# A change to a kernel

A Trainium2 kernel in Tile for eight cores. Each change is traced through the code before it is run; then its result is given, and at the end why.

## The inputs

From the reference program:

~~~python
kernel_name = 'mk_flamingo_gated_d1_seqx_r8_c07e05'
~~~

The reference program's inputs, by name, type and shape, before any split over the cores:

~~~text
x: bfloat16 [16, 56, 128]
ctx_1024: bfloat16 [16, 1500, 128]
g_xattn: bfloat16 [1]
g_ffn: bfloat16 [1]
L0_xattn_Wq: bfloat16 [128, 128]
L0_xattn_bq: bfloat16 [128]
L0_xattn_Wk: bfloat16 [128, 128]
L0_xattn_bk: bfloat16 [128]
L0_xattn_Wv: bfloat16 [128, 128]
L0_xattn_bv: bfloat16 [128]
L0_xattn_Wo: bfloat16 [128, 128]
L0_xattn_bo: bfloat16 [128]
L0_ffn_W1: bfloat16 [8, 128, 512]
L0_ffn_b1: bfloat16 [8, 512]
L0_ffn_W2: bfloat16 [8, 512, 128]
L0_ffn_b2: bfloat16 [8, 128]
L0_ffn_Wr: bfloat16 [128, 8]
L0_ffn_br: bfloat16 [8]
~~~

## The kernel

This version passes the check below.

~~~python
import ml_dtypes
import numpy as np
import concourse.tile as tile
from concourse import mybir
BF = mybir.dt.bfloat16
F32 = mybir.dt.float32
AF = mybir.ActivationFunctionType
ALU = mybir.AluOpType
AX = mybir.AxisListType
L, D, H, DK, E, HID = 56, 128, 16, 8, 8, 512
NB = 2
T = NB * L
EPS = 1e-5
def input_shard_spec():
    return {
        "x": (("core_a", "core_b", "hbm"), None, None),
        "ctx_1024": (("core_a", "core_b", "hbm"), None, None),
    }
def _spectral_rows():
    freq = np.concatenate([np.arange(29), np.arange(1, 28)])
    is_sin = np.arange(56) >= 29
    weight = np.where((freq == 0) | (freq == 28), 1.0, 2.0)
    return freq, is_sin, weight
def _tables():
    freq, is_sin, weight = _spectral_rows()
    n = np.arange(L)
    ang = 2 * np.pi * np.outer(n, freq) / L
    cos, sin = np.cos(ang), np.sin(ang)
    f1 = np.where(is_sin, -sin, cos)
    f2 = np.where(is_sin, cos, sin)
    fwd = np.zeros((128, 2, 128))
    icorr = np.zeros((128, NB, 2, L))
    sfwd = np.zeros((128, 2, 2, 128))
    iout = np.zeros((128, 2, T))
    edc = np.zeros((128, 128))
    for b in range(NB):
        r = slice(64 * b, 64 * b + 56)
        t = slice(L * b, L * b + L)
        fwd[t, 0, r], fwd[t, 1, r] = f1, f2
        icorr[r, b, 0] = (weight * cos).T / (L * DK)
        icorr[r, b, 1] = -(weight * sin).T / (L * DK)
        iout[r, 0, t] = (weight * cos).T / L
        iout[r, 1, t] = -(weight * sin).T / L
        edc[0, 64 * b] = L
        for j in range(2):
            m = min(32, L - 32 * j)
            sfwd[32 * b : 32 * b + m, j, 0, r] = f1[32 * j : 32 * j + m]
            sfwd[32 * b : 32 * b + m, j, 1, r] = f2[32 * j : 32 * j + m]
    eye = np.eye(128)
    cen = eye - 1.0 / 128
    ones = np.zeros((128, T))
    ones[0] = 1.0
    early = fwd.reshape(128, -1)
    late = np.concatenate(
        [
            icorr.reshape(128, -1),
            sfwd.reshape(128, -1),
            iout.reshape(128, -1),
            cen,
            eye,
            edc,
            ones,
        ],
        axis=1,
    )
    return early.astype(ml_dtypes.bfloat16), late.astype(ml_dtypes.bfloat16)
def kernel(tc: tile.TileContext, ins: dict, outs: list) -> None:
    nc = tc.nc
    out = outs[0]
    early_np, late_np = _tables()
    early_d = nc.inline_tensor(early_np, name="dft_early")
    late_d = nc.inline_tensor(late_np, name="dft_late")
    with (
        tc.sbuf_pool(name="w", bufs=1) as wp,
        tc.sbuf_pool(name="work", bufs=1) as sp,
        tc.psum_pool(name="ps", bufs=1) as pp,
    ):
        x = wp.tile([T, D], BF, name="x")
        ctx = wp.tile([T, D], BF, name="ctx")
        fwd = wp.tile([128, 2, 128], BF, name="fwd")
        late = wp.tile([128, late_np.shape[1]], BF, name="late")
        wq = wp.tile([128, D], BF, name="wq")
        wk = wp.tile([128, D], BF, name="wk")
        wv = wp.tile([128, D], BF, name="wv")
        wob = wp.tile([128, 2, D], BF, name="wob")
        wr = wp.tile([128, E], BF, name="wr")
        rows = wp.tile([128, 3, D], BF, name="rows")
        brow = wp.tile([128, E], BF, name="brow")
        b2row = wp.tile([128, E, D], BF, name="b2row")
        b1 = wp.tile([128, HID], BF, name="b1")
        gts = wp.tile([128, 2], BF, name="gts")
        w1 = wp.tile([128, E, HID], BF, name="w1")
        w2 = wp.tile([128, E, 4, D], BF, name="w2")
        negh = wp.tile([T, 1], F32, name="negh")
        nc.sync.dma_start(out=x[:], in_=ins["x"][:].rearrange("b l d -> (b l) d"))
        for b in range(NB):
            nc.scalar.dma_start(out=ctx[L * b : L * b + L, :], in_=ins["ctx_1024"][b, 0:L, :])
        nc.sync.dma_start(out=fwd[:], in_=early_d[:].rearrange("p (s r) -> p s r", s=2))
        nc.sync.dma_start(out=wk[:], in_=ins["L0_xattn_Wk"][:, :])
        nc.scalar.dma_start(out=wq[:], in_=ins["L0_xattn_Wq"][:, :])
        nc.sync.dma_start(out=late[:], in_=late_d[:, :])
        nc.sync.dma_start(out=wv[:], in_=ins["L0_xattn_Wv"][:, :])
        nc.sync.dma_start(out=wob[:, 0, :], in_=ins["L0_xattn_Wo"][:, :])
        w1v = ins["L0_ffn_W1"][:].rearrange("e d h -> d e h")
        w2v = ins["L0_ffn_W2"][:].rearrange("e (p c) d -> p e c d", c=4)
        for e0 in range(0, E, 4):
            nc.sync.dma_start(out=w1[:, e0 : e0 + 4, :], in_=w1v[:, e0 : e0 + 4, :])
            nc.sync.dma_start(out=w2[:, e0 : e0 + 4], in_=w2v[:, e0 : e0 + 4])
        nc.gpsimd.memset(negh[:], -0.5)
        nc.gpsimd.memset(rows[:], 0.0)
        nc.gpsimd.memset(wob[:, 1, :], 0.0)
        nc.gpsimd.memset(b1[:], 0.0)
        nc.gpsimd.memset(brow[:], 0.0)
        nc.gpsimd.memset(b2row[:], 0.0)
        for i, n in enumerate(("L0_xattn_bq", "L0_xattn_bk", "L0_xattn_bv")):
            nc.gpsimd.dma_start(out=rows[0:1, i, :], in_=ins[n][:].unsqueeze(0))
        nc.gpsimd.dma_start(out=wob[0:1, 1, :], in_=ins["L0_xattn_bo"][:].unsqueeze(0))
        nc.gpsimd.dma_start(out=b1[0:E, :], in_=ins["L0_ffn_b1"][:, :])
        nc.gpsimd.dma_start(out=gts[:, 0:1], in_=ins["g_xattn"][:].unsqueeze(0).to_broadcast([128, 1]))
        nc.gpsimd.dma_start(out=gts[:, 1:2], in_=ins["g_ffn"][:].unsqueeze(0).to_broadcast([128, 1]))
        nc.gpsimd.dma_start(out=wr[:], in_=ins["L0_ffn_Wr"][:, :])
        nc.gpsimd.dma_start(out=brow[0:1, :], in_=ins["L0_ffn_br"][:].unsqueeze(0))
        nc.gpsimd.dma_start(out=b2row[0:1], in_=ins["L0_ffn_b2"][:].unsqueeze(0))
        o = 0
        def cut(width):
            nonlocal o
            o += width
            return late[:, o - width : o]
        icorr = cut(NB * 2 * L).rearrange("p (b c t) -> p b c t", b=NB, c=2)
        sfwd = cut(512).rearrange("p (j s r) -> p j s r", j=2, s=2)
        iout = cut(2 * T).rearrange("p (c t) -> p c t", c=2)
        cen_eye = late[:, o : o + 256]
        cut(128)
        eye = cut(128)
        edc = cut(128)
        ones = cut(T)
        def bank(tag, shape, dtype=F32, bufs=1):
            return pp.tile(shape, dtype, name=tag, tag=tag, bufs=bufs)
        st = sp.tile([T, 6], F32, name="st")
        mv = sp.tile([T, 2], F32, name="mv")
        ve = sp.tile([T, 1], F32, name="ve")
        rstd = sp.tile([T, 1], F32, name="rstd")
        xn = sp.tile([T, D], BF, name="xn")
        nc.vector.bn_stats(out=st[:], in_=x[:])
        nc.vector.bn_aggr(out=mv[:], in_=st[:])
        nc.vector.tensor_scalar(out=ve[:], in0=mv[:, 1:2], scalar1=EPS, scalar2=None, op0=ALU.add)
        nc.gpsimd.tensor_tensor(out=rstd[:], in0=ve[:], in1=negh[:], op=ALU.pow)
        nc.vector.tensor_scalar(
            out=xn[:], in0=x[:], scalar1=mv[:, 0:1], scalar2=rstd[:], op0=ALU.subtract, op1=ALU.mult
        )
        tg = sp.tile([128, 2], F32, name="tg")
        nc.scalar.activation(tg[:], gts[:], AF.Tanh)
        zk_p = bank("h", [128, 256], bufs=4)
        nc.tensor.matmul(zk_p[:], ctx[:], fwd[0:T].rearrange("p s r -> p (s r)"), start=True, stop=True)
        zk = sp.tile([128, 2, 128], BF, name="zk")
        nc.scalar.copy(zk[:].rearrange("p s r -> p (s r)"), zk_p[:])
        kv_p = bank("h", [128, 3, 128], bufs=4)
        for s in range(2):
            nc.tensor.matmul(kv_p[:, s, :], zk[:, s, :], wk[:], start=s == 0, stop=False)
            if s == 0:
                nc.tensor.matmul(kv_p[:, s, :], edc, rows[:, 1, :], start=False, stop=False)
        nc.tensor.matmul(kv_p[:, 2, :], zk[:, 0, :], wv[:], start=False, stop=False)
        nc.tensor.matmul(kv_p[:, 2, :], edc, rows[:, 2, :], start=False, stop=True)
        kv = sp.tile([128, 3, 128], BF, name="kv")
        nc.scalar.copy(kv[:], kv_p[:])
        zq_p = bank("h", [128, 128], bufs=4)
        nc.tensor.matmul(zq_p[:], xn[:], fwd[0:T, 0, :], start=True, stop=True)
        zq = sp.tile([128, 128], BF, name="zq")
        nc.scalar.copy(zq[:], zq_p[:])
        q_p = bank("h", [128, 128], bufs=4)
        nc.tensor.matmul(q_p[:], zq[:], wq[:], start=True, stop=False)
        nc.tensor.matmul(q_p[:], edc, rows[:, 0, :], start=False, stop=True)
        prod = sp.tile([128, 2, H, DK], F32, name="prod")
        nc.vector.tensor_tensor(
            out=prod[:].rearrange("p c h d -> p c (h d)"),
            in0=q_p[:].unsqueeze(1).to_broadcast([128, 2, 128]),
            in1=kv[:, 0:2, :],
            op=ALU.mult,
        )
        ps = sp.tile([128, 2, 32], BF, name="ps")
        nc.gpsimd.memset(ps[:], 0.0)
        with nc.allow_low_precision(reason="bf16 spectrum"):
            nc.vector.tensor_reduce(out=ps[:, :, 0:H], in_=prod[:], op=ALU.add, axis=AX.X)
        corr = bank("s", [64, L], bufs=2)
        for b in range(NB):
            for c in range(2):
                nc.tensor.matmul(
                    corr[32 * b : 32 * b + 32, :], ps[:, c, :], icorr[:, b, c, :], start=c == 0, stop=c == 1
                )
        nmax = sp.tile([64, 1], F32, name="nmax")
        top = sp.tile([64, 8], F32, name="top")
        ex = sp.tile([64, L], F32, name="ex")
        sm = sp.tile([64, L], F32, name="sm")
        ssum = sp.tile([64, 1], F32, name="ssum")
        srec = sp.tile([64, 1], F32, name="srec")
        sn = sp.tile([64, 64], BF, name="sn")
        st_ = sp.tile([128, 2, 32], BF, name="st_")
        nc.gpsimd.memset(sn[:], 0.0)
        nc.gpsimd.memset(st_[:], 0.0)
        nc.vector.tensor_reduce(out=nmax[:], in_=corr[:], op=ALU.max, axis=AX.X, negate=True)
        nc.vector.max(out=top[:], in_=corr[:])
        nc.scalar.activation(ex[:], corr[:], AF.Exp, bias=nmax[:])
        nc.vector.scalar_tensor_tensor(
            out=sm[:], in0=corr[:], scalar=top[:, 3:4], in1=ex[:], op0=ALU.is_ge, op1=ALU.mult, accum_out=ssum[:]
        )
        nc.vector.reciprocal(srec[:], ssum[:])
        nc.vector.tensor_scalar(out=sn[:, 0:L], in0=sm[:], scalar1=srec[:], scalar2=None, op0=ALU.mult)
        nc.vector.transpose(out=st_[0:64].rearrange("p j h -> p (j h)"), in_=sn[:])
        s_p = bank("s", [128, 2, H], bufs=2)
        for s in range(2):
            for j in range(2):
                nc.tensor.matmul(s_p[:, s, :], sfwd[:, j, s, :], st_[:, j, 0:H], start=s + j == 0, stop=s + j == 2)
        pv = sp.tile([128, 2, H, DK], BF, name="pv")
        for c in range(2):
            nc.vector.tensor_tensor(
                out=pv[:, c],
                in0=s_p[:, c].unsqueeze(2).to_broadcast([128, H, DK]),
                in1=kv[:, 2, :].rearrange("p (h d) -> p h d", h=H),
                op=ALU.mult,
            )
        ot_p = bank("s", [128, T], bufs=2)
        for c in range(2):
            nc.tensor.matmul(
                ot_p[:], pv[:, c].rearrange("p h d -> p (h d)"), iout[:, c, :], start=c == 0, stop=c == 1
            )
        ot = sp.tile([128, T], BF, name="ot")
        nc.scalar.activation(ot[:], ot_p[:], AF.Copy, scale=tg[:, 0:1])
        xt_p = bank("h", [128, T], BF, bufs=4)
        nc.tensor.transpose(xt_p[:], x[:], eye[0:T, 0:T])
        xt = sp.tile([128, T], BF, name="xt")
        nc.scalar.copy(xt[:], xt_p[:])
        wom = sp.tile([128, 2], F32, name="wom")
        nc.vector.tensor_reduce(out=wom[:], in_=wob[:], op=ALU.add, axis=AX.X)
        wcat = sp.tile([128, 2, 2, D], BF, name="wcat")
        for i in range(2):
            nc.vector.scalar_tensor_tensor(
                out=wcat[:, i, 0, :],
                in0=wom[:, i : i + 1].to_broadcast([128, D]),
                scalar=-1.0 / D,
                in1=wob[:, i, :],
                op0=ALU.mult,
                op1=ALU.add,
            )
        nc.gpsimd.tensor_copy(wcat[:, :, 1, :], wob[:])
        tgrow = sp.tile([128, T], BF, name="tgrow")
        nc.gpsimd.tensor_scalar(out=tgrow[:], in0=ones, scalar1=tg[:, 0:1], scalar2=None, op0=ALU.mult)
        x1_p = bank("s", [T, 2, D], bufs=2)
        x1f = x1_p[:].rearrange("p s d -> p (s d)")
        nc.tensor.matmul(x1f, xt[:], cen_eye, start=True, stop=False)
        nc.tensor.matmul(x1f, tgrow[:], wcat[:, 1].rearrange("p s d -> p (s d)"), start=False, stop=False)
        nc.tensor.matmul(x1f, ot[:], wcat[:, 0].rearrange("p s d -> p (s d)"), start=False, stop=True)
        x1c = sp.tile([T, D], F32, name="x1c")
        sq = sp.tile([T, D], F32, name="sq")
        ssq = sp.tile([T, 1], F32, name="ssq")
        v2 = sp.tile([T, 1], F32, name="v2")
        r2 = sp.tile([T, 1], F32, name="r2")
        x2n = sp.tile([T, D], BF, name="x2n")
        nc.scalar.activation(sq[:], x1_p[:, 0, :], AF.Square, accum_out=ssq[:])
        nc.vector.tensor_scalar(out=v2[:], in0=ssq[:], scalar1=1.0 / D, scalar2=EPS, op0=ALU.mult, op1=ALU.add)
        nc.gpsimd.tensor_tensor(out=r2[:], in0=v2[:], in1=negh[:], op=ALU.pow)
        nc.vector.tensor_scalar(out=x2n[:], in0=x1_p[:, 0, :], scalar1=r2[:], scalar2=None, op0=ALU.mult)
        acc = sp.tile([T, D], F32, name="acc")
        nc.scalar.copy(acc[:], x1_p[:, 1, :])
        xt2_p = bank("s", [128, T], BF, bufs=2)
        nc.tensor.transpose(xt2_p[:], x2n[:], eye[0:T, 0:T])
        xt2 = sp.tile([128, T], BF, name="xt2")
        nc.vector.tensor_copy(xt2[:], xt2_p[:])
        h_ps = []
        for e in range(E):
            h_p = bank("h", [128, 4, T], bufs=4)
            for c in range(4):
                nc.tensor.matmul(
                    h_p[:, c, :],
                    b1[:].rearrange("p (q c) -> p c q", c=4)[:, c, :],
                    eye[:, e : e + 1].to_broadcast([128, T]),
                    start=c == 0,
                    stop=False,
                )
            h_ps.append(h_p)
        lg = bank("s", [T, E], bufs=2)
        hs = []
        for e in range(E):
            for c in range(4):
                nc.tensor.matmul(
                    h_ps[e][:, c, :],
                    w1[:, e, :].rearrange("p (q c) -> p c q", c=4)[:, c, :],
                    xt2[:],
                    start=False,
                    stop=c == 3,
                )
            if e == 0:
                nc.tensor.matmul(lg[:], xt2[:], wr[:], start=True, stop=False)
                nc.tensor.matmul(lg[:], ones, brow[:], start=False, stop=True)
            h_s = sp.tile([128, 4, T], BF, name="h_s", bufs=3)
            nc.scalar.activation(h_s[:], h_ps[e][:], AF.Gelu)
            hs.append(h_s)
            if e == 0:
                t2 = sp.tile([T, 8], F32, name="t2")
                nmid = sp.tile([T, 1], F32, name="nmid")
                th = sp.tile([T, E], F32, name="th")
                mk = sp.tile([T, E], F32, name="mk")
                u = sp.tile([T, E], F32, name="u")
                us = sp.tile([T, 1], F32, name="us")
                ur = sp.tile([T, 1], F32, name="ur")
                wt = sp.tile([T, E], F32, name="wt")
                nc.vector.max(out=t2[:], in_=lg[:])
                nc.vector.tensor_scalar(
                    out=nmid[:], in0=t2[:, 0:1], scalar1=t2[:, 1:2], scalar2=-0.5, op0=ALU.add, op1=ALU.mult
                )
                nc.scalar.activation(th[:], lg[:], AF.Tanh, bias=nmid[:])
                nc.vector.tensor_scalar(out=mk[:], in0=lg[:], scalar1=t2[:, 1:2], scalar2=None, op0=ALU.is_ge)
                nc.vector.scalar_tensor_tensor(
                    out=u[:], in0=th[:], scalar=1.0, in1=mk[:], op0=ALU.add, op1=ALU.mult, accum_out=us[:]
                )
                nc.vector.reciprocal(ur[:], us[:])
                nc.vector.tensor_scalar(
                    out=wt[:], in0=u[:], scalar1=ur[:], scalar2=tg[0:T, 1:2], op0=ALU.mult, op1=ALU.mult
                )
        mine = sp.tile([128, D], BF, name="mine")
        nc.gpsimd.memset(mine[:], 0.0)
        for e in range(E):
            o_p = bank("o", [T, D], bufs=2)
            dst = o_p[:]
            nc.tensor.matmul(dst, ones, b2row[:, e, :], start=True, stop=False)
            for c in range(4):
                nc.tensor.matmul(dst, hs[e][:, c, :], w2[:, e, c, :], start=False, stop=c == 3)
            nc.vector.scalar_tensor_tensor(
                out=mine[0:T, :] if e == E - 1 else acc[:],
                in0=dst,
                scalar=wt[:, e : e + 1],
                in1=acc[:],
                op0=ALU.mult,
                op1=ALU.add,
            )
        every = sp.tile([128, 8, D], BF, name="every")
        with tc.collective(replica_groups=[list(range(8))], shared_outs=[every[:]], sems=1) as cc:
            (recv,) = cc.sems
            cc.remote_dma_broadcast_einops(every[:], mine[:], remote_sem=recv, repeat="R p f -> S p R f")
            cc.wait_inc(recv, 16, acquire=[every[:]])
        nc.sync.dma_start(out=out[:].rearrange("(r b) l d -> (b l) r d", r=8), in_=every[0:T])
~~~

## The check

Each version is built for the chip and then run in the instruction-level simulator with its race detector on. The run must end, and the outputs must be finite and agree with the reference within bounds. A version can fail by a data race, a semaphore race, a deadlock, NaN or inf, wrong values, a read of memory that it has not written, or a refusal by the build. The simulator fills memory that was never written with NaN and refuses most reads of bytes that still belong to an earlier tile. Tile gives a tile its slot at its first write; tiles of one tag take their slots in the order in which the code first writes them, while other ready work may be reordered; a deadlock over slots is found when the kernel is built.

## Change 1, to the kernel above

~~~diff
--- before.py
+++ after.py
@@ -2,6 +2,7 @@
 import numpy as np
 import concourse.tile as tile
 from concourse import mybir
+from concourse.libnrt import PhysicalAddress, get_dma_mask_from_physical, logical_to_physical_core_id
 BF = mybir.dt.bfloat16
 F32 = mybir.dt.float32
 AF = mybir.ActivationFunctionType
@@ -332,9 +333,28 @@
                 op0=ALU.mult,
                 op1=ALU.add,
             )
-        every = sp.tile([128, 8, D], BF, name="every")
-        with tc.collective(replica_groups=[list(range(8))], shared_outs=[every[:]], sems=1) as cc:
+        land = nc.dram_tensor("land", [8, T, D], BF)
+        with tc.collective(replica_groups=[list(range(8))], shared_outs=[land[:]], sems=1) as cc:
             (recv,) = cc.sems
-            cc.remote_dma_broadcast_einops(every[:], mine[:], remote_sem=recv, repeat="R p f -> S p R f")
-            cc.wait_inc(recv, 16, acquire=[every[:]])
-        nc.sync.dma_start(out=out[:].rearrange("(r b) l d -> (b l) r d", r=8), in_=every[0:T])
+            for arm in tc.SwitchCoreId([mybir.EngineType.Pool]):
+                rank = arm.logical % 8
+                base = arm.logical - rank
+                total = 0
+                for r in range(8):
+                    src = logical_to_physical_core_id(base + r, arm.node_id_4)
+                    dst = logical_to_physical_core_id(base, arm.node_id_4)
+                    mask = get_dma_mask_from_physical(src, dst)
+                    total += bin(mask).count("1")
+                    if r == rank:
+                        pa = PhysicalAddress.from_phys(dst, node_id=arm.node_id_4)
+                        cc.remote_dma(
+                            land[rank],
+                            mine[0:T, :],
+                            remote_sem=recv,
+                            dma_engine_mask=mask,
+                            pid=pa.pnc,
+                            routing_id=pa.rid,
+                        )
+                if rank == 0:
+                    cc.wait_inc(recv, total, acquire=[land[:]])
+        nc.sync.dma_start(out=out[:].rearrange("(r b) l d -> r (b l) d", r=8), in_=land[:])
~~~

### Trace

1. The diff, hunk by hunk.
 - Hunk 1 imports `PhysicalAddress`, `get_dma_mask_from_physical` and `logical_to_physical_core_id`. It touches no memory.
 - Hunk 2a removes the SBUF tile `every` [128, 8, D] and adds the DRAM tensor `land` [8, T, D] in BF, with T = 112 and D = 128.
 - Hunk 2b replaces the broadcast by one `cc.remote_dma` per core into `land[rank]`, inside `tc.SwitchCoreId([mybir.EngineType.Pool])`. It uses semaphore `recv`, with the count `total` instead of 16.
 - Hunk 2c puts `cc.wait_inc` under `if rank == 0:`.
 - Hunk 2d makes the final DMA read `land[:]` with the pattern `r (b l) d`.

2. Space and removed waits. `every` took 8 * 128 * 2 = 2048 bytes per partition of SBUF, and those bytes are released. `land` is 8 * 112 * 128 * 2 = 229,376 bytes of HBM, so SBUF use only falls. The removed block held one wait, `cc.wait_inc(recv, 16, acquire=[every[:]])`, which ran on all eight cores and preceded the output DMA. Its replacement is examined in step 6.

3. Shapes of the send. Is the source the same size as the destination? `land[rank]` is [112, 128] and `mine[0:T, :]` is [112, 128], both BF. The old send moved all 128 partitions, and the `nc.gpsimd.memset(mine[:], 0.0)` supplied partitions 112 to 127. The new send leaves those out. Partitions 0 to 111 are written by the last `scalar_tensor_tensor`, where `e == E - 1` selects `mine[0:T, :]`. That write precedes the send through the tile's dependency, so every source byte has a writer.

4. Shapes of the output DMA. `out` is [16, 56, 128], and `"(r b) l d -> r (b l) d"` with r = 8 gives b = 2, hence [8, 112, 128]. `land[:]` has that shape. Slot r holds core r's two batch rows with index b * 56 + l, which is the order of `x` loaded as `"b l d -> (b l) d"`. The dtype of `out` is not printed, but the old line used the same queue with a BF source, and `land` is BF as well. A DRAM to DRAM copy needs no engine access. The layout is right wherever `land` is full.

5. Addresses of the sends, with ranks by hand. Each arm computes `rank = arm.logical % 8` and `base = arm.logical - rank`. The inner loop computes `dst = logical_to_physical_core_id(base, arm.node_id_4)`, and `base` does not depend on `r`.
 - Arm with logical 0: rank 0, base 0. At r = 0 it sends to core 0, slot `land[0]`. Trips r = 1 to 7 only add to `total`.
 - Arm with logical 3: rank 3, base 0. Trips 0 to 2 add to `total`, trip 3 sends to core 0, slot `land[3]`, and trips 4 to 7 add.
 - Arm with logical 7: rank 7, base 0. Trip 7 sends to core 0, slot `land[7]`.
 So all eight sends go to one core, the one at `base`. The slots are disjoint, so the senders do not overwrite one another.

6. The wait on the receiver. Does `total` match the arrivals? On core 0, `total` sums the set bits of `get_dma_mask_from_physical(src, dst)` for the eight sources, and each source passes the same `mask` as `dma_engine_mask`. The Trainium skill, in its DMA page, says that completion increments come from the participating engines as their data lands, and that only the full count shows all of it has landed. If one engine of the mask gives one increment, `total` is exactly the full count. The old form agrees: eight senders and a wait of 16 fit two increments per sender. How `remote_dma` counts is left out of the printed lines. The wait sums over all eight sources, core 0's own send included, so it follows the design of the sends and no miscount shows.

7. Can the wait hang, or meet a wrong increment? On core 0 the arrivals come from sends that depend on each sender's `mine`, with no circular wait. On ranks 1 to 7 `recv` receives nothing, because no `dst` names them, and no wait is placed there. Thus no wait is left unmet, and two different increments do not compete for a partial threshold, since core 0 asks for the whole sum.

8. The final DMA on core 0. The `acquire=[land[:]]` of the wait names the tensor that the sync DMA reads, so Tile has an access to order against. On that core the copy reads eight written slots, 57,344 elements in bytes 0 to 114,687.

9. Correction to step 8: 8 * 112 * 128 = 114,688 elements, each 2 bytes, so the copy covers bytes 0 to 229,375. This is all of `land`, and all of it is written on core 0.

10. The final DMA on the other cores. Who writes `land` on core 3 before `nc.sync.dma_start(out=..., in_=land[:])` reads it? The DMA stands outside the switch and outside `if rank == 0:`, so every core issues it.
 - Local writers: the only line that names `land` as a destination is `cc.remote_dma(land[rank], ...)`, and its `pid` and `routing_id` come from `dst`, the physical core of `base`.
 - Remote writers: from step 5, the sends of ranks 0 to 7 all target core 0. None targets core 3.
 - Initial values: `nc.dram_tensor("land", [8, T, D], BF)` carries no data, unlike the `nc.inline_tensor` tables, and no memset or DMA fills it.
 So on core 3, and likewise on 1, 2, 4, 5, 6 and 7, all 229,376 bytes of `land` are unwritten when the output DMA reads them. Even rank 3's own result went to core 0 and not into its own `land[3]`. In the old version, `repeat="R p f -> S p R f"` and the unconditional wait delivered all eight slots to every core's `every`.

11. Could those seven reads be harmless? They would be if the check looked only at core 0's output and tolerated unwritten DRAM in a copy elsewhere. Which cores' outputs are compared is not printed. The check as stated fails a read of memory that the version has not written, and the simulator has NaN in such memory, so `out` on seven cores would be NaN if the copy were let through.

12. Remaining places. The engine list of the switch is Pool alone, and the final DMA is on the sync queue; whether `remote_dma` takes a DRAM destination in `shared_outs` is not shown by the printed lines. The Trainium skill's hang page mentions remote DMAs into HBM, so the destination as such is possible. No crossbar transpose runs in this kernel, so that page's warning about transposes beside remote writes does not apply.

13. Weighing. Core 0 looks sound: disjoint slots, matching shapes and a full count. Ranks 1 to 7 copy a `land` that no line writes, on every schedule and with no race involved. The read of unwritten DRAM comes first, and NaN in `out` would be its consequence. The doubt that remains is whether only core 0's output counts and whether a plain copy of unwritten DRAM is reported. The forecast is a failure by reading memory that was never written.

Verdict before the run: it reads memory that it has not written, or goes out of bounds (chance of passing: 30 in 100).

### Result

The version produced NaN or inf.

~~~text
concourse.bass_interp.WorkerFailure: Worker process crashed during simulation: 2 (exit code 1), 3 (exit code 1)
Worker 2 raised bass_rust.NonfiniteError: land has 114688 nan elements, 100%
(The other workers' errors are in this exception's `raised`, and on stderr.)
~~~

## Trying a fix

Step 10 found this fault. The message's 114688 NaN elements, 100%, on workers 2 and 3 are the whole of `land`, 8 * 112 * 128, on cores that no `dst` names. A repair must deliver every slot to every core, since each one writes `out`.

~~~diff
--- before.py
+++ after.py
@@ -342,19 +342,16 @@
                 total = 0
                 for r in range(8):
-                    src = logical_to_physical_core_id(base + r, arm.node_id_4)
-                    dst = logical_to_physical_core_id(base, arm.node_id_4)
-                    mask = get_dma_mask_from_physical(src, dst)
-                    total += bin(mask).count("1")
-                    if r == rank:
-                        pa = PhysicalAddress.from_phys(dst, node_id=arm.node_id_4)
-                        cc.remote_dma(
-                            land[rank],
-                            mine[0:T, :],
-                            remote_sem=recv,
-                            dma_engine_mask=mask,
-                            pid=pa.pnc,
-                            routing_id=pa.rid,
-                        )
-                if rank == 0:
-                    cc.wait_inc(recv, total, acquire=[land[:]])
+                    peer = logical_to_physical_core_id(base + r, arm.node_id_4)
+                    me = logical_to_physical_core_id(arm.logical, arm.node_id_4)
+                    total += bin(get_dma_mask_from_physical(peer, me)).count("1")
+                    pa = PhysicalAddress.from_phys(peer, node_id=arm.node_id_4)
+                    cc.remote_dma(
+                        land[rank],
+                        mine[0:T, :],
+                        remote_sem=recv,
+                        dma_engine_mask=get_dma_mask_from_physical(me, peer),
+                        pid=pa.pnc,
+                        routing_id=pa.rid,
+                    )
+                cc.wait_inc(recv, total, acquire=[land[:]])
         nc.sync.dma_start(out=out[:].rearrange("(r b) l d -> r (b l) d", r=8), in_=land[:])
~~~

Each arm now sends its `mine` to all eight cores, so all slots of every `land` are filled. Each receiver counts the masks of its own eight incoming paths, and its output copy waits for that sum. The new risks are the eight sends per core and totals that differ between arms. Whether each mask bit gives exactly one increment was never shown by a passing run, and a miscount would appear as a deadlock or a race. Chance of passing: 77 in 100.

The patched version passed the check.

The run confirms that all eight slots reach each core's `land` before its output copy; it was not run on a chip. It cures the fault and keeps the DRAM landing and `cc.remote_dma`, but gives up the gather to one core: each core sends eight times. The try's "must deliver every slot to every core" is not shown: which cores' outputs are compared is not printed. The try also gives the count for workers 2 and 3, but the message prints it for worker 2 alone and lists worker 3 only as crashed. No miscount of mask bits appeared.

## Why change 1 failed

A DRAM tensor like `land`, from `nc.dram_tensor` with no `kind="ExternalInput"`, carries no data, and an announced count supplies none: each core that reads its own copy needs a write into that copy. Before the change the broadcast filled `every` on all cores, which protected the output DMA.

On a chip the other cores would copy leftover HBM bytes into `out`; nothing there reports it.

The trace in hindsight. Step 10 decided it. Three steps contain false words. Step 2 says that the old wait "ran on all eight cores"; `cc.wait_inc` by default executes nothing, and it was the output DMA, reading the acquired `every`, that waited for the count on each core. Step 7 says of ranks 1 to 7 "no wait is placed there"; the DMA after the join waits for the largest count over the arms, up to which the join pads the other arms, so the wait is met without data. Step 8's "57,344 elements in bytes 0 to 114,687" is wrong; step 9 already gives the right 114,688 elements and 229,376 bytes. Of step 11's doubts one is settled: the copy of unwritten DRAM is refused as NaN. Which cores' outputs are compared stays open. Step 6's increments per engine rested on left-out lines; the patched version, which sums mask bits in the same way over each core's own arrivals, bears the count out in the simulator. It also settles step 12's doubt: `remote_dma` takes a DRAM destination in `shared_outs`.

To carry over. When an all-core broadcast becomes a gather to one core, check each read after the per-core arms on every core: one that still reads the landing buffer needs a writer on that core, and a wait alone supplies no data.
